# A change to a kernel

A Trainium2 kernel in raw Bass. Each change is traced through the code before it is run; then its result is given, and at the end why.

## The inputs

From the reference program:

~~~python
kernel_name = 'mk_metaformer_d1_conv_nchw256_r2_1e14a9'
~~~

The reference program's inputs, by name, type and shape:

~~~text
x: float32 [32, 128, 56, 56]
L0_conv_w: float32 [128, 128, 3, 3]
L0_conv_b: float32 [128]
L0_conv_gamma: float32 [128]
L0_conv_beta: float32 [128]
L0_ffn_attention_mask: float32 [8, 1, 1, 2048]
L0_ffn_wr: float32 [128, 1]
L0_ffn_br: float32 [1]
L0_ffn_w1: float32 [128, 512]
L0_ffn_b1: float32 [512]
L0_ffn_w2: float32 [512, 128]
L0_ffn_b2: float32 [128]
~~~

## The kernel

This version passes the check below.

~~~python
import numpy as np
import concourse.bass as bass
from concourse import mybir
from contextlib import ExitStack
C = 128
SIDE = 56
TOK = SIDE * SIDE
ROWS = 8
T = ROWS * SIDE
NCH = TOK // T
TAPS = 9
PAD = SIDE + 2
TILE = 112
NT = TOK // TILE
TPG = T // TILE
HID = 512
NB = HID // C
TOP = max(1, int(0.5 * TOK)) - 1
HALF = (NCH + 1) // 2
CAND = 16
COLS = 32
NQ = C // COLS
SUB = C // CAND
SLEN = TOK // SUB
ROUNDS = 8
MR_ROWS, MR_COLS = 98, 32
EPS = 1e-5
PIECES = 3
T_SCALE = 1024.0
W_TOP = 2.0 ** 14
K_ID, K_CEN, K_STRI, K_TRIU, K_ONES, K_CAND, K_CIDX, K_MHALF, K_END = (
    0, 128, 256, 384, 416, 544, 560, 561, 561 + NT)
def constants():
    t = np.zeros((C, K_END), np.float32)
    p, q = np.arange(C)[:, None], np.arange(C)[None, :]
    t[:, K_ID:K_ID + C] = p == q
    t[:, K_CEN:K_CEN + C] = (p == q) - 1.0 / C
    t[:, K_CAND:K_CAND + CAND - 1] = p % CAND == q[:, 1:CAND]
    t[:, K_STRI:K_STRI + C] = p < q
    t[:, K_TRIU:K_TRIU + MR_COLS] = p <= q[:, :MR_COLS]
    t[:, K_ONES:K_ONES + C] = 1.0
    t[:, K_CIDX] = np.arange(C) % CAND
    t[:, K_MHALF:K_END] = -0.5
    return t
POS = 2 * NB * NCH
RELU_AT = [9, 10, 21, 29, 34, 42, 50]
TRANSPOSE_AT = [1, 3, 4, 5, 9, 10, 11]
VAR_AT = 11
STAT_AT = 23
NORM_AT = [31, 39, 51, 54, 63, 72, 74]
BASE_AT = [35, 42, 54, 58, 65, 74, 83]
ROUTER_AT = [26]
COUNT_AT = [36, 39, 43, 46, 50, 53, 56, 61]
MASK_AT = 67
SCAN_AT = 68
OUT_AT = [25, 28, 31, 34, 38, 44, 49]
GATE_OUT_AT = 17
ROWS_AT = 24
def block_kernel(nc, consts, x_in, cw_in, cb_in, gamma_in, beta_in, wr_in, br_in, w1_in, b1_in,
                 w2_in, b2_in, out, n_img):
    f32, f32r = mybir.dt.float32, mybir.dt.float32r
    bf16, f16, i32 = mybir.dt.bfloat16, mybir.dt.float16, mybir.dt.int32
    ALU = mybir.AluOpType
    ACT = mybir.ActivationFunctionType
    AX = mybir.AxisListType
    x_v = x_in.rearrange("b c h w -> (b c) (h w)")
    out_v = out.rearrange("b c h w -> (b c) (h w)")
    y_dram = nc.dram_tensor("y_int", [n_img * C, TOK], f16).ap()
    g_dram = nc.dram_tensor("gate_row", [n_img, TOK], f32).ap()
    w_dram = nc.dram_tensor("w_row", [n_img, TOK], f32).ap()
    with ExitStack() as ctx:
        def sb(name, shape, dt):
            return ctx.enter_context(nc.sbuf_tensor(name, shape, dt))
        def sem(name):
            return ctx.enter_context(nc.semaphore(name))
        kt = sb("kt", [C, K_END], f32)
        ident = kt[:, K_ID:K_ID + C]
        centre_r = sb("centre_r", [C, C], f32r)
        ones_b = sb("ones_b", [C, C], bf16)
        cwT = sb("cwT", [C, TAPS, C], bf16)
        w1_h = sb("w1_h", [C, HID], f16)
        w1_l = sb("w1_l", [C, HID], f16)
        w1_s = sb("w1_s", [C, HID], f32)
        w2_c = sb("w2_c", [C, NB, C], f32)
        b1c = sb("b1c", [C, NB], f32)
        cols = sb("cols", [C, 8], f32)
        cb_c, gamma_c, beta_c, b2_c, wr_c, br_c = (cols[:, i:i + 1] for i in range(6))
        wsel_h = sb("wsel_h", [C, 2 * COLS], f16)
        wsel_l = sb("wsel_l", [C, 2 * COLS], f16)
        wr_s = sb("wr_s", [C, 1], f32)
        norms = sb("norms", [C, 2], f32)
        roots = sb("roots", [C, 2], f32)
        up = sb("up", [C, 2], f32)
        undo = sb("undo", [C, 2], f32)
        sm = sb("sm", [C, 32], f32)
        (bound, abs_sum, bn_ve, bn_r, mean_y, bias_d) = (sm[:, i:i + 1] for i in range(6))
        half = sm[:, 6:8]
        squares = sm[:, 8:10]
        wmean = sm[:, 16:16 + TAPS]
        bn_mv = sm[:, 26:28]
        ident_b = sb("ident_b", [C, C], bf16)
        steps = sb("steps", [C, ROUNDS], f32)
        candc = sb("candc", [C, ROUNDS], f32)
        neg_b = sb("neg_b", [C, 1], f32)
        cand0 = sb("cand0", [C, 1], f32)
        alpha = sb("alpha", [C, 1], f32)
        bn_s = sb("bn_s", [C, 1], f32)
        bn_t = sb("bn_t", [C, 1], f32)
        xb = [sb(f"xb{b}", [C, TOK], f32) for b in range(2)]
        y16 = [sb(f"y16{b}", [C, TOK], f16) for b in range(2)]
        base = [sb(f"base{b}", [C, TOK], f32) for b in range(2)]
        yo = [sb(f"yo{b}", [C, TOK], f32) for b in range(2)]
        th = sb("th", [C, TOK], f16)
        tl = sb("tl", [C, TOK], f16)
        sg = [yo[b][:, 0:PAD * PAD // 2].bitcast(bf16).rearrange("p (r w) -> p r w", w=PAD) for b in range(2)]
        bnst = base[0][:, 0:n_img * NCH * 6].rearrange("p (g s) -> p g s", s=6)
        xh = [sb(f"xh{b}", [C, T], f32r) for b in range(2)]
        xl = [sb(f"xl{b}", [C, T], f32r) for b in range(2)]
        zr = [sb(f"zr{b}", [C, T], f32) for b in range(2)]
        ur = [sb(f"ur{b}", [C, T], f32) for b in range(2)]
        tr = [sb(f"tr{b}", [C, T], f32) for b in range(2)]
        hs = [sb(f"hs{b}", [C, NB, T], f32) for b in range(2)]
        cw, cwc = (o[:, TOK - C * TAPS:TOK] for o in yo)
        cwa = base[1][:, 0:C * TAPS]
        cws = base[1][:, C * TAPS:C * TAPS * 3 // 2].bitcast(bf16).rearrange("o (t i) -> o t i", i=C)
        w1_f = base[1][:, 2 * C * TAPS:2 * C * TAPS + HID]
        rows = sb("rows", [C, TOK], bf16)
        st = sb("st", [TILE, NT, 6], f32)
        stw = sb("stw", [TILE, 6, NT], f32)
        rm = sb("rm", [TILE, 2, NT], f32)
        rms = sb("rms", [NT, PIECES, 2, TILE], bf16)
        rrest = sb("rrest", [NT, 2, TILE], f32)
        wrow = sb("wrow", [C, T], f32)
        wse = sb("wse", [C, SLEN], f32)
        junk = sb("junk", [C, SLEN], bf16)
        wk = sb("wk", [MR_ROWS, MR_COLS], f32)
        mk = sb("mk", [MR_ROWS, 8, MR_COLS], f32)
        gate_all = sb("gate_all", [C, TOK], f32)
        et = sb("et", [MR_COLS, MR_ROWS], f32)
        srch = sb("srch", [C, 8], f32)
        lo_c, cand_c, rowg_c, rowe_c, off_c, idx_c = (srch[:, i:i + 1] for i in range(6))
        cnt_c = sb("cnt_c", [C, 1], f16)
        cand_sel = sb("cand_sel", [C, CAND - 1], f16)
        reached = sb("reached", [C, CAND - 1], f32)
        ps = ctx.enter_context(nc.psum_tensor("ps", [C, 8, 512], f32))
        H_BANK, Y_BANK, T_BANK, BC0, BC1 = 0, 4, 5, 6, 7
        CEN_BANK, CONV_BANK = 0, 2
        ties_sb = mk[:, 2, :]
        cnt_ps = ps[:, T_BANK, 0:CAND - 1]
        off_ps = ps[0:MR_ROWS, T_BANK, T:T + 1]
        cw_loaded = sem("cw_loaded")
        kt_loaded = sem("kt_loaded")
        x0_begun = sem("x0_begun")
        params_in = sem("params_in")
        prep = sem("prep")
        prep_pool = sem("prep_pool")
        squares_ready = sem("squares_ready")
        squares_summed = sem("squares_summed")
        bound_ready = sem("bound_ready")
        bound_rooted = sem("bound_rooted")
        cw_centred = sem("cw_centred")
        abs_summed = sem("abs_summed")
        cw_signed = sem("cw_signed")
        cw_transposed = sem("cw_transposed")
        tables_ready = sem("tables_ready")
        var_bn_ready = sem("var_bn_ready")
        bn_rooted = sem("bn_rooted")
        cw_ready = sem("cw_ready")
        border_clear = sem("border_clear")
        x_in_s = [sem(f"x_in{b}") for b in range(2)]
        xh_ready = sem("xh_ready")
        split_ready = sem("split_ready")
        centred = sem("centred")
        signed = sem("signed")
        conv_done = sem("conv_done")
        y_copied = sem("y_copied")
        bn_taken = sem("bn_taken")
        y_saved = [sem(f"y_saved{b}") for b in range(2)]
        coef_ready = sem("coef_ready")
        xy_in = [[sem(f"xy_in{b}_{part}") for part in range(2)] for b in range(2)]
        relu_ready = sem("relu_ready")
        x1_ready = sem("x1_ready")
        transposed = sem("transposed")
        stats_taken = sem("stats_taken")
        stat_step = sem("stat_step")
        var_ready = sem("var_ready")
        rstd_ready = sem("rstd_ready")
        mr_ready = sem("mr_ready")
        stat_rows = sem("stat_rows")
        rms_h = sem("rms_h")
        rms_ready = sem("rms_ready")
        norm_rows_in = sem("norm_rows_in")
        bc_stats = sem("bc_stats")
        u_ready = sem("u_ready")
        t_ready = sem("t_ready")
        base_ready = sem("base_ready")
        th_ready = sem("th_ready")
        tl_ready = sem("tl_ready")
        w_done = sem("w_done")
        w_taken = sem("w_taken")
        w_saved = sem("w_saved")
        w_search_in = sem("w_search_in")
        w_mask_in = sem("w_mask_in")
        part_counts = sem("part_counts")
        counts_summed = sem("counts_summed")
        search_step = sem("search_step")
        mask_step = sem("mask_step")
        ties_ready = sem("ties_ready")
        ties_t = sem("ties_t")
        ties_copied = sem("ties_copied")
        ties_scanned = sem("ties_scanned")
        gate_ready = sem("gate_ready")
        gate_saved = sem("gate_saved")
        gate_in = [sem(f"gate_in{part}") for part in range(2)]
        h_done = sem("h_done")
        h_ready = sem("h_ready")
        y_done = sem("y_done")
        y_taken = sem("y_taken")
        gated = sem("gated")
        out_ready = sem("out_ready")
        out_saved = [sem(f"out_saved{b}") for b in range(2)]
        def wait_count(eng, semaphore, value):
            if not (isinstance(value, int) and value <= 0):
                eng.wait_ge(semaphore, value)
        def pairs(eng, body, first, last, lo, hi):
            for n in range(lo, first):
                body(n, n % 2)
            turns = (last - first) // 2
            with eng.Fori(0, turns) as k:
                body(k * 2 + first, first % 2)
                body(k * 2 + (first + 1), (first + 1) % 2)
            for n in range(first + 2 * turns, hi):
                body(n, n % 2)
        def is_int(n):
            return isinstance(n, int)
        def has(n, low=0, high=n_img):
            return not is_int(n) or low <= n < high
        def cut(t, c, size=T):
            return t[:, c * size:(c + 1) * size]
        LOW_PART_AT = [p + 1 for p in NORM_AT]
        def due(table, shift, n, b, pos):
            steps = [table] if is_int(table) else table
            found = []
            for at, m, mb in ((pos, n + shift, (b + shift) % 2), (pos + POS, n + shift - 1, (b + shift + 1) % 2)):
                if at in steps and has(m):
                    found.append((m, mb, steps.index(at)))
            return found
        def done(table, shift, n, pos):
            steps = [table] if is_int(table) else table
            if is_int(n):
                return sum((m - shift) * POS + p < n * POS + pos for m in range(n_img) for p in steps)
            return (n + shift) * len(steps) + (sum(p < pos for p in steps) - sum(p - POS >= pos for p in steps))
        MASK_STEPS = 5
        PART = (slice(0, HALF * T), slice(HALF * T, TOK))
        P1 = (1, n_img - 1)
        P2 = (3, n_img - 3)
        block = ctx.enter_context(nc.Block())
        @block.sync
        def _(sp):
            sp.dma_start(cw, cw_in.rearrange("o i h w -> o (i h w)")).then_inc(cw_loaded, 16)
            sp.dma_start(xb[0][:, 0:HALF * T], x_v[0:C, 0:HALF * T]).then_inc(x0_begun, 16)
            sp.dma_start(xb[0][:, HALF * T:TOK], x_v[0:C, HALF * T:TOK]).then_inc(x_in_s[0], 16)
            sp.dma_start(xb[1][:, :], x_v[C:2 * C, :]).then_inc(x_in_s[1], 16)
            sp.dma_start(w1_f, w1_in).then_inc(params_in, 16)
            sp.dma_start(w2_c[:, :, :], w2_in.rearrange("(n p) d -> p n d", p=C)).then_inc(params_in, 16)
            for i, p in enumerate((cb_in, gamma_in, beta_in, b2_in)):
                sp.dma_start(cols[:, i:i + 1], p.rearrange("(c a) -> c a", a=1)).then_inc(params_in, 16)
            sp.dma_start(wr_c, wr_in).then_inc(params_in, 16)
            sp.dma_start(br_c, br_in.rearrange("(a n) -> a n", a=1).to_broadcast([C, 1])).then_inc(params_in, 16)
            for j in range(NB):
                sp.dma_start(b1c[:, j:j + 1], b1_in[j * C:(j + 1) * C].rearrange("(c a) -> c a", a=1)
                             ).then_inc(params_in, 16)
            def load_x(n, b, part):
                sp.dma_start(xb[b][:, PART[part]], x_v[bass.ds(n * C, C), PART[part]]).then_inc(xy_in[b][part], 16)
            def load_y(n, b, part):
                sp.dma_start(y16[b][:, PART[part]], y_dram[bass.ds(n * C, C), PART[part]]
                             ).then_inc(xy_in[b][part], 16)
            def phase1(n, b):
                sp.wait_ge(split_ready, (n + 1) * NCH)
                if has(n + 2):
                    sp.dma_start(xb[b][:, :], x_v[bass.ds((n + 2) * C, C), :]).then_inc(x_in_s[b], 16)
                else:
                    for part in range(2):
                        load_x(n + 2 - n_img, b, part)
                sp.wait_ge(y_copied, (n + 1) * NCH)
                sp.dma_start(y_dram[bass.ds(n * C, C), :], y16[b][:, :]).then_inc(y_saved[b], 16)
            pairs(sp, phase1, 1, n_img - 2, 0, n_img)
            for b in range(2):
                sp.wait_ge(y_saved[b], 16 * (n_img // 2))
                sp.wait_ge(bn_taken, (n_img - 1 + b) * NCH)
                for part in range(2):
                    load_y(b, b, part)
            def store(n, b, part):
                sp.wait_ge(out_ready, n * NCH + (HALF, NCH)[part])
                sp.dma_start(out_v[bass.ds(n * C, C), PART[part]], yo[b][:, PART[part]]).then_inc(out_saved[b], 16)
            def phase2(n, b):
                if has(n + 2, 2):
                    sp.wait_ge(base_ready, n * NCH + HALF)
                    load_x(n + 2, b, 0)
                    load_y(n + 2, b, 0)
                if has(n - 1):
                    sp.wait_ge(gate_ready, n)
                    sp.dma_start(g_dram[bass.ds(n - 1, 1), :].rearrange("a (r t) -> (a r) t", t=MR_COLS),
                                 mk[:, 5, :]).then_inc(gate_saved, 16)
                if has(n + 1):
                    sp.wait_ge(rms_ready, n + 2)
                    for s in range(PIECES):
                        sp.dma_start(rows[s:s + 1, :].rearrange("a (j p) -> a j p", p=TILE),
                                     rms[:, s, 0, :]).then_inc(norm_rows_in, 16)
                if has(n):
                    sp.wait_ge(w_taken, n + 1)
                    for part in range(2):
                        count = min(NQ, NCH - part * NQ)
                        sp.dma_start(w_dram[bass.ds(n, 1), part * NQ * T:(part * NQ + count) * T]
                                     .rearrange("a (c t) -> (a c) t", t=T),
                                     wrow[part:part + (count - 1) * COLS + 1:COLS, :]).then_inc(w_saved, 16)
                    sp.wait_ge(w_saved, (n + 1) * 32)
                    w_n = w_dram[bass.ds(n, 1), :]
                    sp.dma_start(wse[:, :], w_n.rearrange("a (s t) -> s a t", s=SUB).to_broadcast([SUB, CAND, SLEN])
                                 ).then_inc(w_search_in, 16)
                    sp.dma_start(wk[:, :], w_n.rearrange("a (r t) -> (a r) t", t=MR_COLS)).then_inc(w_mask_in, 16)
                if has(n + 2, 2):
                    sp.wait_ge(base_ready, (n + 1) * NCH)
                    load_x(n + 2, b, 1)
                    load_y(n + 2, b, 1)
                if has(n - 1):
                    store(n - 1, 1 - b, 0)
                    store(n - 1, 1 - b, 1)
            pairs(sp, phase2, *P2, -2, n_img + 1)
            for b in range(2):
                sp.wait_ge(out_saved[b], 32 * (n_img // 2))
        @block.gpsimd
        def _(pool):
            for b in range(2):
                nc.gpsimd.memset(sg[b], 0.0).then_inc(border_clear, 1)
            nc.gpsimd.memset(wsel_h[:, :], 0.0).then_inc(prep_pool, 1)
            nc.gpsimd.memset(wsel_l[:, :], 0.0).then_inc(prep_pool, 1)
            pool.wait_ge(bound_ready, 1)
            nc.gpsimd.tensor_tensor(roots[:, :], norms[:, :], half, ALU.pow).then_inc(bound_rooted, 1)
            pool.wait_ge(var_bn_ready, 1)
            nc.gpsimd.tensor_tensor(bn_r, bn_ve, kt[:, K_MHALF:K_MHALF + 1], ALU.pow).then_inc(bn_rooted, 1)
            def residual(n, b, c):
                pool.wait_ge(relu_ready, n * NCH + c + 1)
                nc.gpsimd.tensor_tensor(cut(xb[b], c), cut(xb[b], c), zr[(b + c) % 2][:, :],
                                        ALU.add).then_inc(x1_ready, 1)
            def low_part(n, b, c):
                pool.wait_ge(th_ready, n * NCH + c + 1)
                nc.gpsimd.tensor_tensor(cut(tl, c), tr[(b + c) % 2][:, :], cut(th, c),
                                        ALU.subtract).then_inc(tl_ready, 1)
            def add_base(m, b, c):
                g = m * NCH + c
                pool.wait_ge(gated, g + 1)
                pool.wait_ge(base_ready, g + 1)
                nc.gpsimd.tensor_tensor(cut(yo[b], c), cut(yo[b], c), cut(base[b], c),
                                        ALU.add).then_inc(out_ready, 1)
            def phase2(n, b):
                for pos in range(POS):
                    for m, mb, _ in due(VAR_AT + 1, 1, n, b, pos):
                        pool.wait_ge(var_ready, m + 1)
                        nc.gpsimd.tensor_tensor(rm[:, 0, :], stw[:, 5, :], kt[0:TILE, K_MHALF:K_END],
                                                ALU.pow).then_inc(rstd_ready, 1)
                    for m, mb, c in due(RELU_AT, 2, n, b, pos):
                        residual(m, mb, c)
                    for m, mb, c in due(LOW_PART_AT, 1, n, b, pos):
                        if has(m - 1):
                            pool.wait_ge(h_done, ((m - 1) * NCH + c + 1) * NB)
                            pool.wait_ge(w_done, m)
                        low_part(m, mb, c)
                    for m, mb, c in due([p + 1 for p in OUT_AT], -1, n, b, pos):
                        add_base(m, mb, c)
            pairs(pool, phase2, *P2, -2, n_img + 1)
        @block.scalar
        def _(act):
            act.dma_start(kt[:, :], consts).then_inc(kt_loaded, 16)
            act.wait_ge(cw_centred, 1)
            nc.scalar.activation(cwa, cwc, ACT.Abs, accum_out=abs_sum).then_inc(abs_summed, 1)
            nc.scalar.activation(cws, cwc.rearrange("o (i t) -> o t i", t=TAPS),
                                 ACT.Sign).then_inc(cw_signed, 1)
            for t in range(TAPS):
                act.wait_ge(cw_transposed, t + 1)
                nc.scalar.activation(cwT[:, t, :], ps[:, t % 2, 0:C // 2].bitcast(bf16),
                                     ACT.Copy).then_inc(cw_ready, 1)
            def sign(n, b, c):
                g = n * NCH + c
                act.wait_ge(centred, g + 1)
                if c == 0:
                    if has(n - 2):
                        act.wait_ge(conv_done, (n - 1) * NCH)
                    if is_int(n) and n < 2:
                        act.wait_ge(border_clear, n + 1)
                bank = CEN_BANK + (b + c) % 2
                nc.scalar.activation(sg[b][:, 1 + c * ROWS:1 + (c + 1) * ROWS, 1:1 + SIDE],
                                     ps[:, bank, 0:T].rearrange("p (r w) -> p r w", w=SIDE),
                                     ACT.Sign).then_inc(signed, 1)
            for c in range(NCH):
                sign(0, 0, c)
            def phase1(n, b):
                for c in range(NCH):
                    act.wait_ge(conv_done, n * NCH + c + 1)
                    if c == 0 and has(n - 2):
                        act.wait_ge(y_saved[b], (n - b) * 8)
                        act.wait_ge(bn_taken, (n - 1) * NCH)
                    nc.scalar.activation(cut(y16[b], c), ps[:, CONV_BANK + (b + c) % 2, 0:T],
                                         ACT.Copy).then_inc(y_copied, 1)
                    if has(n + 1):
                        sign(n + 1, 1 - b, c)
            pairs(act, phase1, 3, n_img - 1, 0, n_img)
            act.wait_ge(coef_ready, 2)
            def phase2(n, b):
                for pos in range(POS):
                    slot, j = divmod(pos, 2 * NB)
                    if j < NB and has(n):
                        g = n * NCH + slot
                        act.wait_ge(h_done, g * NB + j + 1)
                        if j == 0:
                            wait_count(act, y_done, g - 1)
                        nc.scalar.activation(hs[(b + slot) % 2][:, j, :], ps[:, H_BANK + j, 0:T],
                                             ACT.Gelu_apprx_tanh, bias=b1c[:, j:j + 1],
                                             scale=undo[:, 1:2]).then_inc(h_ready, 1)
                    if j == 2 * NB - 1 and (has(n) and slot > 0 or slot == 0 and has(n - 1)):
                        c = (slot - 1) % NCH
                        m, mb = (n, b) if slot > 0 else (n - 1, 1 - b)
                        act.wait_ge(y_done, m * NCH + c + 1)
                        if c == 0 and has(m - 2):
                            act.wait_ge(out_saved[mb], (m - mb) * 16)
                        nc.scalar.activation(cut(yo[mb], c), ps[:, Y_BANK, 0:T], ACT.Identity,
                                             bias=b2_c).then_inc(y_taken, 1)
                    for m, mb, _ in due(ROWS_AT, 1, n, b, pos):
                        act.wait_ge(rms_ready, m + 1)
                        for s in range(PIECES):
                            act.dma_start(rows[32 + s:33 + s, :].rearrange("a (j p) -> a j p", p=TILE),
                                          rms[:, s, 1, :]).then_inc(norm_rows_in, 16)
                    for m, mb, _ in due(GATE_OUT_AT, -1, n, b, pos):
                        act.wait_ge(gate_saved, (m + 1) * 16)
                        if has(m - 1):
                            act.wait_ge(gated, m * NCH)
                        for part in range(2):
                            act.dma_start(gate_all[:, PART[part]], g_dram[bass.ds(m, 1), PART[part]]
                                          .to_broadcast([C, (HALF, NCH - HALF)[part] * T])).then_inc(gate_in[part], 16)
                    for m, mb, c in due(RELU_AT, 2, n, b, pos):
                        if c in (0, HALF):
                            act.wait_ge(xy_in[mb][c // HALF], (m - mb) * 16 + 32)
                        wait_count(act, x1_ready, m * NCH + c - 1)
                        nc.scalar.activation(zr[(mb + c) % 2][:, :], cut(y16[mb], c), ACT.Relu,
                                             bias=bn_t[:, :], scale=bn_s[:, :]).then_inc(relu_ready, 1)
                    for m, mb, c in due(LOW_PART_AT, 1, n, b, pos):
                        if has(m - 1):
                            act.wait_ge(h_done, ((m - 1) * NCH + c + 1) * NB)
                            act.wait_ge(w_done, m)
                        act.wait_ge(t_ready, m * NCH + c + 1)
                        nc.scalar.activation(cut(th, c), tr[(mb + c) % 2][:, :], ACT.Copy).then_inc(th_ready, 1)
            pairs(act, phase2, *P2, -2, n_img + 1)
        @block.vector
        def _(dve):
            done = [0]
            def link(ins):
                done[0] += 1
                ins.then_inc(prep, 1)
                dve.wait_ge(prep, done[0])
            V = nc.vector
            dve.wait_ge(kt_loaded, 16)
            V.tensor_copy(ident_b[:, :], ident).then_inc(tables_ready, 1)
            V.tensor_copy(centre_r[:, :], kt[:, K_CEN:K_CEN + C]).then_inc(tables_ready, 1)
            def split(n, b, c):
                g = n * NCH + c
                if is_int(n) and n == 0:
                    if c in (0, HALF):
                        dve.wait_ge(x_in_s[0] if c else x0_begun, 16)
                elif c == 0:
                    dve.wait_ge(x_in_s[b], (n - b) * 8 + 16)
                wait_count(dve, centred, g - 1)
                V.tensor_copy(xh[(b + c) % 2][:, :], cut(xb[b], c)).then_inc(xh_ready, 1)
            def split_low(n, b, c):
                dve.wait_ge(xh_ready, n * NCH + c + 1)
                V.tensor_tensor(xl[(b + c) % 2][:, :], cut(xb[b], c), xh[(b + c) % 2][:, :].bitcast(f32),
                                ALU.subtract).then_inc(split_ready, 1)
            dve.wait_ge(cw_loaded, 16)
            link(V.tensor_reduce(wmean, cw.rearrange("o (i t) -> o t i", t=TAPS), AX.X, ALU.add))
            link(V.tensor_scalar(wmean, wmean, 1.0 / C, None, ALU.mult))
            cw3 = cw.rearrange("o (i t) -> o i t", t=TAPS)
            cwc3 = cwc.rearrange("o (i t) -> o i t", t=TAPS)
            for t in range(TAPS):
                last = V.tensor_scalar(cwc3[:, :, t], cw3[:, :, t], wmean[:, t:t + 1], -1.0, ALU.subtract, ALU.max)
            link(last)
            V.tensor_scalar(cwc, cwc, 1.0, None, ALU.min).then_inc(cw_centred, 1)
            for c in range(NCH):
                split(0, 0, c)
                split_low(0, 0, c)
            def batch_stats(n, b, c):
                g = n * NCH + c
                dve.wait_ge(y_copied, g + 1)
                V.bn_stats(bnst[:, bass.ds(g, 1), :], cut(y16[b], c)).then_inc(bn_taken, 1)
            def phase1(n, b):
                for c in range(NCH):
                    if has(n + 1):
                        split(n + 1, 1 - b, c)
                        split_low(n + 1, 1 - b, c)
                    if c:
                        batch_stats(n, b, c - 1)
                    elif has(n - 1):
                        batch_stats(n - 1, 1 - b, NCH - 1)
            phase1(0, 0)
            dve.wait_ge(params_in, 16 * N_PARAMS)
            V.tensor_copy(cand_sel[:, :], kt[:, K_CAND:K_CAND + CAND - 1])
            V.tensor_copy(ones_b[:, :], kt[:, K_ONES:K_ONES + C])
            V.memset(half, 0.5)
            V.tensor_tensor(squares[:, 0:1], wr_c, wr_c, ALU.mult)
            link(V.tensor_tensor(w1_s[:, :], w1_f, w1_f, ALU.mult))
            V.tensor_reduce(squares[:, 1:2], w1_s[:, :], AX.X, ALU.add).then_inc(squares_ready, 1)
            phase1(1, 1)
            dve.wait_ge(squares_summed, 1)
            link(V.tensor_scalar(norms[:, :], ps[:, BC0, 0:2], float(C), 1e-30, ALU.mult, ALU.add))
            V.tensor_scalar(norms[:, 1:2], norms[:, 1:2], 1.0 / C, None, ALU.mult).then_inc(bound_ready, 1)
            phase1(2, 0)
            dve.wait_ge(bound_rooted, 1)
            link(V.tensor_scalar(undo[:, :].bitcast(i32), roots[:, :].bitcast(i32), 0x7F800000, None,
                                 ALU.bitwise_and))
            link(V.tensor_scalar(undo[:, :], undo[:, :], 1.0 / W_TOP, None, ALU.mult))
            link(V.reciprocal(up[:, :], undo[:, :]))
            V.tensor_scalar(undo[:, :], undo[:, :], 1.0 / T_SCALE, None, ALU.mult)
            V.tensor_scalar(w1_s[:, :], w1_f, up[:, 1:2], None, ALU.mult)
            link(V.tensor_scalar(wr_s[:, :], wr_c, up[:, 0:1], None, ALU.mult))
            dve.wait_ge(prep_pool, 2)
            V.tensor_copy(w1_h[:, :], w1_s[:, :])
            link(V.tensor_copy(wsel_h[:, COLS:COLS + 1], wr_s[:, :]))
            V.tensor_tensor(w1_l[:, :], w1_s[:, :], w1_h[:, :], ALU.subtract)
            link(V.tensor_tensor(wsel_l[:, COLS:COLS + 1], wr_s[:, :], wsel_h[:, COLS:COLS + 1], ALU.subtract))
            link(V.scalar_tensor_tensor(lo_c, br_c, -1.0, br_c, ALU.mult, ALU.max))
            link(V.tensor_tensor(bound, roots[:, 0:1], lo_c, ALU.add))
            link(V.tensor_scalar(bound.bitcast(i32), bound.bitcast(i32), 0x7F800000, None, ALU.bitwise_and))
            link(V.tensor_scalar(neg_b[:, :], bound, -2.0, None, ALU.mult))
            for r in range(ROUNDS):
                last = V.tensor_scalar(steps[:, r:r + 1], neg_b[:, :], -2.0 / CAND ** (r + 1), None, ALU.mult)
            link(last)
            link(V.tensor_scalar(candc[:, :], steps[:, :], kt[:, K_CIDX:K_CIDX + 1], None, ALU.mult))
            link(V.tensor_tensor(cand0[:, :], neg_b[:, :], candc[:, 0:1], ALU.add))
            pairs(dve, phase1, 3, n_img - 1, 3, n_img)
            batch_stats(n_img - 1, (n_img - 1) % 2, NCH - 1)
            dve.wait_ge(bn_taken, n_img * NCH)
            link(V.bn_aggr(bn_mv, bnst[:, :, :]))
            dve.wait_ge(abs_summed, 1)
            link(V.tensor_scalar(alpha[:, :], abs_sum, 1.0 / (C * TAPS), None, ALU.mult))
            link(V.scalar_tensor_tensor(mean_y, bn_mv[:, 0:1], alpha[:, :], cb_c, ALU.mult, ALU.add))
            link(V.tensor_scalar(bn_ve, bn_mv[:, 1:2], alpha[:, :], alpha[:, :], ALU.mult, ALU.mult))
            V.tensor_scalar(bn_ve, bn_ve, EPS, None, ALU.add).then_inc(var_bn_ready, 1)
            link(V.tensor_tensor(bias_d, cb_c, mean_y, ALU.subtract))
            dve.wait_ge(bn_rooted, 1)
            link(V.tensor_tensor(bn_r, bn_r, gamma_c, ALU.mult))
            V.tensor_tensor(bn_s[:, :], bn_r, alpha[:, :], ALU.mult).then_inc(coef_ready, 1)
            V.scalar_tensor_tensor(bn_t[:, :], bias_d, bn_r, beta_c, ALU.mult, ALU.add).then_inc(coef_ready, 1)
            def tile_stats(m, c):
                dve.wait_ge(transposed, m * NCH + c + 1)
                for i in range(TPG):
                    last = V.bn_stats(st[:, c * TPG + i, :], ps[0:TILE, BC0 + c % 2, i * C:(i + 1) * C])
                last.then_inc(stats_taken, 1)
            STAT_STEPS = 6
            mean2, dif, m2sum, sq, var_c, ve_c = (stw[:, i, :] for i in range(6))
            def link_stat(ins, m, j):
                ins.then_inc(stat_step, 1)
                dve.wait_ge(stat_step, m * STAT_STEPS + j)
            def token_variance(m):
                dve.wait_ge(stats_taken, (m + 1) * NCH)
                V.tensor_tensor(mean2, st[:, :, 1], st[:, :, 4], ALU.add)
                link_stat(V.tensor_tensor(dif, st[:, :, 1], st[:, :, 4], ALU.subtract), m, 1)
                V.tensor_tensor(m2sum, st[:, :, 2], st[:, :, 5], ALU.add)
                link_stat(V.tensor_tensor(sq, dif, dif, ALU.mult), m, 2)
                link_stat(V.scalar_tensor_tensor(var_c, sq, C / 4.0, m2sum, ALU.mult, ALU.add), m, 3)
                V.tensor_scalar(ve_c, var_c, 1.0 / C / T_SCALE ** 2, EPS / T_SCALE ** 2, ALU.mult,
                                ALU.add).then_inc(var_ready, 1)
            def mean_over_std(m):
                dve.wait_ge(rstd_ready, m + 1)
                V.scalar_tensor_tensor(rm[:, 1, :], mean2, 0.5, rm[:, 0, :], ALU.mult, ALU.mult).then_inc(mr_ready, 1)
            def split_stats(m):
                dve.wait_ge(stat_rows, m + 1)
                src = ps[0:NT, BC0, 0:2 * C].rearrange("j (q p) -> j q p", q=2)[:, :, 0:TILE]
                link_stat(V.tensor_copy(rms[:, 0, :, :], src), m, 4)
                link_stat(V.tensor_tensor(rrest[:, :, :], src, rms[:, 0, :, :], ALU.subtract), m, 5)
                link_stat(V.tensor_copy(rms[:, 1, :, :], rrest[:, :, :]), m, 6)
                V.tensor_tensor(rms[:, 2, :, :], rrest[:, :, :], rms[:, 1, :, :], ALU.subtract).then_inc(rms_ready, 1)
            def scale_tokens(m, b, c):
                g = m * NCH + c
                ring = (b + c) % 2
                dve.wait_ge(bc_stats, 2 * g + 1)
                V.tensor_tensor(ur[ring][:, :], cut(xb[b], c), ps[:, BC0, 0:T], ALU.mult).then_inc(u_ready, 1)
            def centre_tokens(m, b, c):
                g = m * NCH + c
                ring = (b + c) % 2
                dve.wait_ge(bc_stats, 2 * g + 2)
                dve.wait_ge(u_ready, g + 1)
                wait_count(dve, th_ready, g - 1)
                wait_count(dve, tl_ready, g - 1)
                V.tensor_tensor(tr[ring][:, :], ur[ring][:, :], ps[:, BC1, 0:T], ALU.subtract).then_inc(t_ready, 1)
            def token_base(m, b, c):
                g = m * NCH + c
                ring = (b + c) % 2
                dve.wait_ge(t_ready, g + 1)
                if has(m - 2):
                    dve.wait_ge(out_ready, (m - 2) * NCH + c + 1)
                V.scalar_tensor_tensor(cut(base[b], c), tr[ring][:, :], 1.0 / T_SCALE, cut(xb[b], c), ALU.mult,
                                       ALU.add).then_inc(base_ready, 1)
            def take_router(n):
                dve.wait_ge(w_done, n + 1)
                if has(n - 1):
                    dve.wait_ge(w_saved, n * 32)
                V.tensor_scalar(wrow[:, :], ps[:, T_BANK, 0:T], undo[:, 0:1], br_c,
                                ALU.mult, ALU.add).then_inc(w_taken, 1)
            SEARCH_STEPS = 3 * ROUNDS - 1
            def count_above(n, r):
                if r == 0:
                    dve.wait_ge(w_search_in, (n + 1) * 16)
                else:
                    dve.wait_ge(search_step, n * SEARCH_STEPS + 3 * r)
                with nc.allow_low_precision(reason="integers up to SLEN"):
                    V.tensor_scalar(junk[:, :], wse[:, :], cand0[:, :] if r == 0 else cand_c, None, ALU.is_ge,
                                    ALU.add, accum_out=cnt_c[:, :]).then_inc(part_counts, 1)
            def choose(n, r):
                dve.wait_ge(counts_summed, n * ROUNDS + r + 1)
                V.tensor_scalar(reached[:, :], cnt_ps, float(TOP), None, ALU.is_ge, ALU.add,
                                accum_out=idx_c).then_inc(search_step, 1)
            def raise_end(n, r):
                dve.wait_ge(search_step, n * SEARCH_STEPS + 3 * r + 1)
                V.tensor_scalar(lo_c, idx_c, steps[:, r:r + 1], neg_b[:, :] if r == 0 else lo_c,
                                ALU.mult, ALU.add).then_inc(search_step, 1)
            def next_candidate(n, r):
                dve.wait_ge(search_step, n * SEARCH_STEPS + 3 * r + 2)
                if r + 1 < ROUNDS:
                    V.tensor_scalar(cand_c, lo_c, candc[:, r + 1:r + 2], None, ALU.add).then_inc(search_step, 1)
            above, at_least, ties, keep, chosen, gate = (mk[:, i, :] for i in range(6))
            R = slice(0, MR_ROWS)
            def link_mask(ins, n, j):
                ins.then_inc(mask_step, 1)
                dve.wait_ge(mask_step, n * MASK_STEPS + j)
            def find_ties(n):
                dve.wait_ge(w_mask_in, (n + 1) * 16)
                V.tensor_scalar(at_least, wk[:, :], lo_c[R, :], 0.0, ALU.subtract, ALU.is_ge)
                link_mask(V.tensor_scalar(above, wk[:, :], lo_c[R, :], steps[R, ROUNDS - 1:ROUNDS],
                                          ALU.subtract, ALU.is_ge), n, 1)
                link_mask(V.tensor_tensor(ties, at_least, above, ALU.subtract), n, 2)
                V.tensor_reduce(rowg_c[R, :], above, AX.X, ALU.add)
                V.tensor_reduce(rowe_c[R, :], ties, AX.X, ALU.add).then_inc(ties_ready, 1)
            def copy_ties(n):
                dve.wait_ge(ties_t, n + 1)
                V.tensor_copy(et[:, :], ps[0:MR_COLS, T_BANK, 0:MR_ROWS])
                V.tensor_copy(off_c[R, :], off_ps).then_inc(ties_copied, 1)
            def gates(n):
                dve.wait_ge(ties_scanned, n + 1)
                dve.wait_ge(ties_copied, n + 1)
                link_mask(V.tensor_scalar(keep, ps[R, T_BANK, C:C + MR_COLS], off_c[R, :], float(TOP),
                                          ALU.add, ALU.is_le), n, 3)
                link_mask(V.tensor_tensor(keep, keep, ties, ALU.mult), n, 4)
                link_mask(V.tensor_tensor(chosen, above, keep, ALU.add), n, 5)
                if has(n - 1):
                    dve.wait_ge(gate_saved, n * 16)
                V.tensor_tensor(gate, chosen, wk[:, :], ALU.mult).then_inc(gate_ready, 1)
            def apply_gate(m, b, c):
                g = m * NCH + c
                dve.wait_ge(gate_in[c // HALF], (m + 1) * 16)
                dve.wait_ge(y_taken, g + 1)
                V.tensor_tensor(cut(yo[b], c), cut(yo[b], c), cut(gate_all, c), ALU.mult).then_inc(gated, 1)
            def phase2(n, b):
                for pos in range(POS):
                    at = (n, b, pos)
                    rounds = due(COUNT_AT, 0, *at)
                    for m, mb, r in rounds:
                        choose(m, r)
                    for m, mb, _ in due(COUNT_AT[0] - 1, 0, *at):
                        count_above(m, 0)
                    for m, mb, _ in due(MASK_AT, 0, *at):
                        copy_ties(m)
                    for m, mb, _ in due(SCAN_AT, 0, *at):
                        gates(m)
                    for m, mb, c in due(TRANSPOSE_AT, 1, *at):
                        tile_stats(m, c)
                    for m, mb, c in due(NORM_AT, 1, *at):
                        scale_tokens(m, mb, c)
                    for m, mb, r in rounds:
                        raise_end(m, r)
                    for m, mb, c in due([p + 1 for p in NORM_AT], 1, *at):
                        centre_tokens(m, mb, c)
                    for m, mb, _ in due(STAT_AT - 1, 1, *at):
                        mean_over_std(m)
                    for m, mb, c in due(OUT_AT, -1, *at):
                        apply_gate(m, mb, c)
                    for m, mb, r in rounds:
                        next_candidate(m, r)
                    for m, mb, _ in due(ROUTER_AT[-1] + 1, 0, *at):
                        take_router(m)
                    for m, mb, _ in due(VAR_AT, 1, *at):
                        token_variance(m)
                    for m, mb, _ in due(STAT_AT, 1, *at):
                        split_stats(m)
                    for m, mb, c in due(BASE_AT, 1, *at):
                        token_base(m, mb, c)
                    for m, mb, r in rounds:
                        if r + 1 < ROUNDS:
                            count_above(m, r + 1)
                        else:
                            find_ties(m)
            pairs(dve, phase2, *P2, -1, n_img + 1)
        @block.tensor
        def _(pe):
            M = nc.tensor.matmul
            pe.wait_ge(tables_ready, 2)
            pe.wait_ge(cw_signed, 1)
            for t in range(TAPS):
                wait_count(pe, cw_ready, t - 1)
                nc.tensor.transpose(ps[:, t % 2, 0:C // 2].bitcast(bf16), cws[:, t, :],
                                    ident_b[:, :]).then_inc(cw_transposed, 1)
            pe.wait_ge(cw_ready, TAPS)
            def centre(n, b, c):
                g = n * NCH + c
                pe.wait_ge(split_ready, g + 1)
                wait_count(pe, signed, g - 1)
                bank = ps[:, CEN_BANK + (b + c) % 2, 0:T]
                M(bank, centre_r[:, :], xh[(b + c) % 2][:, :], start=True, stop=False)
                M(bank, centre_r[:, :], xl[(b + c) % 2][:, :], start=False, stop=True).then_inc(centred, 1)
            def conv(n, b, c):
                g = n * NCH + c
                pe.wait_ge(signed, n * NCH + min(c + 2, NCH))
                wait_count(pe, y_copied, g - 1)
                bank = ps[:, CONV_BANK + (b + c) % 2, 0:T].rearrange("p (r w) -> p r w", w=SIDE)
                for t in range(TAPS):
                    dy, dx = divmod(t, 3)
                    last = M(bank, cwT[:, t, :], sg[b][:, c * ROWS + dy:c * ROWS + dy + ROWS, dx:dx + SIDE],
                             start=t == 0, stop=t == TAPS - 1)
                last.then_inc(conv_done, 1)
            for c in range(NCH):
                centre(0, 0, c)
            def phase1(n, b):
                for c in range(NCH):
                    conv(n, b, c)
                    if has(n + 1):
                        centre(n + 1, 1 - b, c)
            phase1(0, 0)
            pe.wait_ge(squares_ready, 1)
            M(ps[:, BC0, 0:2], kt[:, K_ONES:K_ONES + C], squares, start=True, stop=True).then_inc(squares_summed, 1)
            pairs(pe, phase1, *P1, 1, n_img)
            pe.wait_ge(y_copied, n_img * NCH)
            pe.wait_ge(bn_taken, n_img * NCH)
            def transposes(m, b, c, n, pos):
                pe.wait_ge(x1_ready, m * NCH + c + 1)
                wait_count(pe, t_ready if c % 2 else u_ready, done(NORM_AT, 1, n, pos))
                if c > 1:
                    pe.wait_ge(stats_taken, m * NCH + c - 1)
                for i in range(TPG):
                    lo = c * T + i * TILE
                    last = nc.tensor.transpose(ps[0:TILE, BC0 + c % 2, i * C:(i + 1) * C], xb[b][:, lo:lo + TILE], ident)
                last.then_inc(transposed, 1)
            def router(n, b, part):
                chunks = range(part * NQ, min(NCH, (part + 1) * NQ))
                pe.wait_ge(tl_ready, n * NCH + chunks[-1] + 1)
                if part == 0 and has(n - 1):
                    pe.wait_ge(mask_step, (n - 1) * MASK_STEPS + 3)
                for i, (w, t) in enumerate(((wsel_h, th), (wsel_h, tl), (wsel_l, th))):
                    for q, c in enumerate(chunks):
                        last = M(ps[q * COLS:(q + 1) * COLS, T_BANK, 0:T], w[:, COLS - part:2 * COLS - part], cut(t, c),
                                 start=part == 0 and i == 0, stop=c + NQ >= NCH and i == 2)
                if part == 1:
                    last.then_inc(w_done, 1)
            def rows_of_stats(m, n, pos):
                pe.wait_ge(mr_ready, m + 1)
                wait_count(pe, u_ready, done(NORM_AT, 1, n, pos))
                for q in range(2):
                    last = nc.tensor.transpose(ps[0:NT, BC0, q * C:q * C + TILE], rm[:, q, :],
                                               ident[0:TILE, 0:TILE])
                last.then_inc(stat_rows, 1)
            def spread_stats(m, b, c, n, pos):
                g = m * NCH + c
                if c == 0:
                    pe.wait_ge(norm_rows_in, (m + 1) * 2 * PIECES * 16)
                wait_count(pe, u_ready, g)
                wait_count(pe, stats_taken, done(TRANSPOSE_AT, 1, n, pos + 1))
                wait_count(pe, rms_ready, done(STAT_AT, 1, n, pos + 1))
                M(ps[:, BC0, 0:T], ones_b[0:PIECES, :], cut(rows[0:PIECES, :], c), start=True, stop=True).then_inc(bc_stats, 1)
                wait_count(pe, t_ready, g)
                M(ps[:, BC1, 0:T], ones_b[32:32 + PIECES, :], cut(rows[32:32 + PIECES, :], c), start=True, stop=True).then_inc(bc_stats, 1)
            def hidden(n, b, c, j):
                g = n * NCH + c
                if j == 0:
                    pe.wait_ge(tl_ready, g + 1)
                wait_count(pe, h_ready, (g - 1) * NB + j + 1)
                bank = ps[:, H_BANK + j, 0:T]
                blk = slice(j * C, (j + 1) * C)
                M(bank, w1_h[:, blk], cut(th, c), start=True, stop=False)
                M(bank, w1_h[:, blk], cut(tl, c), start=False, stop=False)
                M(bank, w1_l[:, blk], cut(th, c), start=False, stop=True).then_inc(h_done, 1)
            def output(n, b, c, j):
                g = n * NCH + c
                if j == 0:
                    wait_count(pe, y_taken, g)
                first, final = j == 0, j == NB - 1
                bank = ps[:, Y_BANK, 0:T]
                pe.wait_ge(h_ready, g * NB + j + 1)
                last = M(bank, w2_c[:, j, :], hs[(b + c) % 2][:, j, :], start=first, stop=final)
                if j == NB - 1:
                    last.then_inc(y_done, 1)
            def sum_counts(n, r):
                pe.wait_ge(part_counts, n * ROUNDS + r + 1)
                if r == 0:
                    pe.wait_ge(w_taken, n + 1)
                M(cnt_ps, cnt_c[:, :].to_broadcast([C, C]), cand_sel[:, :], start=True,
                  stop=True).then_inc(counts_summed, 1)
            def transpose_ties(n):
                pe.wait_ge(ties_ready, n + 1)
                R = slice(0, MR_ROWS)
                nc.tensor.transpose(ps[0:MR_COLS, T_BANK, 0:MR_ROWS], ties_sb, ident[R, R])
                M(off_ps, kt[R, K_ONES:K_ONES + MR_ROWS], rowg_c[R, :], start=True, stop=False)
                M(off_ps, kt[R, K_STRI:K_STRI + MR_ROWS], rowe_c[R, :], start=False, stop=True).then_inc(ties_t, 1)
            def scan_ties(n):
                pe.wait_ge(ties_copied, n + 1)
                M(ps[0:MR_ROWS, T_BANK, C:C + MR_COLS], et[:, :], kt[0:MR_COLS, K_TRIU:K_TRIU + MR_COLS],
                  start=True, stop=True).then_inc(ties_scanned, 1)
            def phase2(n, b):
                for pos in range(POS):
                    c, j = divmod(pos, 2 * NB)
                    if j < NB and has(n):
                        hidden(n, b, c, j)
                    if j >= NB and c > 0 and has(n):
                        output(n, b, c - 1, j - NB)
                    if j >= NB and c == 0 and has(n - 1):
                        output(n - 1, 1 - b, NCH - 1, j - NB)
                    at = (n, b, pos)
                    for m, mb, c in due(TRANSPOSE_AT, 1, *at):
                        transposes(m, mb, c, n, pos)
                    for m, mb, _ in due(ROUTER_AT, 0, *at):
                        for part in range(2):
                            router(m, mb, part)
                    for m, mb, r in due(COUNT_AT, 0, *at):
                        sum_counts(m, r)
                    for m, mb, _ in due(MASK_AT, 0, *at):
                        transpose_ties(m)
                    for m, mb, _ in due(SCAN_AT, 0, *at):
                        scan_ties(m)
                    for m, mb, _ in due(STAT_AT, 1, *at):
                        rows_of_stats(m, n, pos)
                    for m, mb, c in due(NORM_AT, 1, *at):
                        spread_stats(m, mb, c, n, pos)
            pairs(pe, phase2, *P2, -1, n_img + 1)
N_PARAMS = 12
_INS = ["x", "L0_conv_w", "L0_conv_b", "L0_conv_gamma", "L0_conv_beta", "L0_ffn_wr", "L0_ffn_br",
        "L0_ffn_w1", "L0_ffn_b1", "L0_ffn_w2", "L0_ffn_b2"]
def kernel(**inputs):
    import concourse.bacc as _bacc
    from concourse.bass_utils import run_bass_kernel_spmd as _run
    nc = _bacc.Bacc("TRN2", target_bir_lowering=False, num_devices=1)
    arrays = {"consts": constants()}
    for name in _INS:
        arrays[name] = np.ascontiguousarray(inputs[name])
    args = [nc.dram_tensor(name, a.shape, mybir.dt.from_np(a.dtype), kind="ExternalInput").ap()
            for name, a in arrays.items()]
    shape = arrays["x"].shape
    args.append(nc.dram_tensor("result", shape, mybir.dt.float32, kind="ExternalOutput").ap())
    block_kernel(nc, *args, shape[0])
    r = _run(nc, [arrays], core_ids=[0])
    return r.results[0]["result"]
~~~

## The check

Each version is built for the chip and then run in the instruction-level simulator with its race detector on. The run must end, and the outputs must be finite and agree with the reference within bounds. A version can fail by a data race, a semaphore race, a deadlock, NaN or inf, wrong values, a read of memory that it has not written, or a refusal by the build. The simulator fills memory that was never written with NaN and refuses most reads of bytes that still belong to an earlier tile.

## Change 1, to the kernel above

~~~diff
--- before.py
+++ after.py
@@ -43,18 +43,18 @@
     t[:, K_MHALF:K_END] = -0.5
     return t
 POS = 2 * NB * NCH
-RELU_AT = [9, 10, 21, 29, 34, 42, 50]
+RELU_AT = [9, 14, 20, 28, 34, 41, 48]
 TRANSPOSE_AT = [1, 3, 4, 5, 9, 10, 11]
 VAR_AT = 11
 STAT_AT = 23
 NORM_AT = [31, 39, 51, 54, 63, 72, 74]
-BASE_AT = [35, 42, 54, 58, 65, 74, 83]
+BASE_AT = [40, 44, 54, 58, 65, 74, 83]
 ROUTER_AT = [26]
-COUNT_AT = [36, 39, 43, 46, 50, 53, 56, 61]
-MASK_AT = 67
-SCAN_AT = 68
-OUT_AT = [25, 28, 31, 34, 38, 44, 49]
-GATE_OUT_AT = 17
+COUNT_AT = [36, 41, 46, 52, 58, 63, 68, 72]
+MASK_AT = 76
+SCAN_AT = 79
+OUT_AT = [35, 39, 43, 47, 52, 57, 63]
+GATE_OUT_AT = 27
 ROWS_AT = 24
 def block_kernel(nc, consts, x_in, cw_in, cb_in, gamma_in, beta_in, wr_in, br_in, w1_in, b1_in,
                  w2_in, b2_in, out, n_img):
~~~

### Trace

1. The hunk alters position tables only.
 - RELU_AT moves chunks 1, 2, 3, 5 and 6: `zr`, `xb`, `relu_ready`, `x1_ready`.
 - BASE_AT moves chunks 0 and 1 to 40 and 44: `tr`, `base`, `base_ready`.
 - COUNT_AT spreads to 72: `cnt_ps` in T_BANK, `cnt_c`, `part_counts`, `counts_summed`, `search_step`.
 - MASK_AT goes from 67 to 76 and SCAN_AT from 68 to 79: T_BANK, `mk`, `et`, `mask_step`, `gate_ready`.
 - OUT_AT goes from [25..49] to [35, 39, 43, 47, 52, 57, 63]: `yo`, `gate_all`, `gated`, `out_ready`.
 - GATE_OUT_AT goes from 17 to 27: `gate_all`, `gate_in`.

2. Rule for positions. `POS = 2 * NB * NCH` = 2·4·7 = 56. `due` matches `(pos, n + shift)` and `(pos + POS, n + shift - 1)`. A table entry p below 56 with shift s runs for image m in trip n = m − s. An entry of 56 or more runs in trip n = m − s + 1, at p − 56.

3. RELU_AT has shift 2 and all its entries are below 56. Image m is handled in trip m − 2. Chunk 0 at 9 needs part 0 of the loads, and chunk 4 at 34 needs part 1. Sync issues part 1 in its own phase2(n), after `base_ready` reaches (n+1)·7. The last base of image n is at 83, which is trip n position 27. `w_taken` also comes at 27. Both precede 34. The ring `zr` is guarded by `wait_count(act, x1_ready, m * NCH + c - 1)`. Closed.

4. BASE_AT: does `tr` survive until its new read? Chunk 0 is written at NORM+1 = 32, read at 40, and its ring half is rewritten by chunk 2 at 52. Chunk 1 is written at 40, read at 44, and rewritten at 55. All are on the Vector queue: `dve.wait_ge(t_ready, g + 1)` orders the read after the write, and `dve.wait_ge(u_ready, g + 1)` in `centre_tokens` orders the rewrite, since `scale_tokens` of the rewriting chunk (51, 54), which it waits for, is issued after that read. `base` is reused from image m−2 under `out_ready, (m - 2) * NCH + c + 1`. In trip n the adds for n−1 come at 36, 40, 44, 48, 53, 58 and 64, while bases for n+1 come at 40, 44, 54, 58, 65, 74 and 83. Each add has the earlier position, so this wait does not form a cycle.

5. COUNT_AT, shift 0. Rounds 4 to 7 at 58, 63, 68 and 72 fall in the next trip at 2, 7, 12 and 16. Mask comes at 20, scan at 23. Can the router of trip n at 26 overwrite T_BANK too early? It waits `mask_step, (n - 1) * MASK_STEPS + 3`, which is incremented by the first `keep` operation, the last reader of the bank. The gates run at 23 on both queues, before 26, so no cycle. `wse` and `wk` are reloaded after `w_taken` reaches n+1. Its increment comes from the Vector instruction at 27, behind the last count (issued at 12) and the gates (23). At shared positions 7 and 16 TensorE issues `sum_counts` before `spread_stats`, and Vector runs `choose` before `scale_tokens`. Same order, closed.

6. For the last image, n_img−1, the wrapped counts, mask and scan run in trip n_img. All engines run that trip: `pairs(..., n_img + 1)` excludes n_img+1 and includes n_img. These entries complete.

7. GATE_OUT_AT 27, shift −1. Image n−1 is broadcast in trip n after `gate_saved`. Vector gates it at 23 and sync then saves it. `act.wait_ge(gated, m * NCH)` with m = n−1 needs all of image n−2, whose last entry, 63, is at trip n position 7. 7 precedes 27. The first use of `gate_in` is at 35. Closed in the middle trips.

8. OUT_AT, middle trip. Image m chunks 0 to 4 run in trip m+1 at 35 to 52. Chunks 5 and 6 (57, 63) run in trip m+2 at 1 and 7, with the Pool adds at 2 and 8. Is `yo[b]` overwritten first? ScalarE writes chunk 0 of image m+2 at trip m+2 position 15, after `act.wait_ge(out_saved[mb], (m - mb) * 16)` for the then-current image. Sync stores after `out_ready`, complete at position 8. 8 precedes 15, so neither a race nor a steady-state cycle is seen.

9. OUT_AT, last image m = n_img−1. By step 2, entries 57 and 63 with shift −1 need trip n = m + 2 = n_img + 1. Vector runs `pairs(dve, phase2, *P2, -1, n_img + 1)`, whose tail is `range(first + 2 * turns, hi)`. The last trip is n_img. There, at position 1, `due` forms m = n + shift − 1 = n_img − 2, so chunk 5 of the previous image is gated. Image n_img−1 matches only positions 35, 39, 43, 47 and 52. Does another trip or a tail after the loop issue the remaining two? Nothing follows `pairs` on Vector or Pool.

10. Pool, same arithmetic: `due([p + 1 for p in OUT_AT], -1, ...)` gives 58 and 64, also in the absent trip n_img+1. So `out_ready` ends at 7·n_img − 2. `gated` ends at the same value.

11. The consumer: sync phase2(n_img) calls `store(n_img - 1, 1 - b, 0)`, which waits (n_img−1)·7 + 4 and passes. It then calls `store(n_img - 1, 1 - b, 1)`, which waits (n_img−1)·7 + 7 = 7·n_img. The semaphore stops 2 short. The old table's largest entry was 49, with its add at 50, so both fitted within trip n_img. The missing increments are not supplied elsewhere: `out_ready` is incremented only in `add_base`.

12. Weighing. The race checks in steps 3 to 8 close on explicit waits, so no earlier race is expected. The missing gate and add for chunks 5 and 6 of the last image are certain on every schedule. They would be wrong output, but the run does not reach its end: sync waits for `out_ready` for ever. The forecast is a hang at the final store.

Verdict before the run: it deadlocks (chance of passing: 3 in 100).

### Result

The version deadlocked.

~~~text
DeadlockException: Deadlock detected!
simulate(): machine quiescent with 5 timeline(s) still parked — deadlock:
  The program has branches, so an instruction said to be still to come may never run.
  Core 0: SP is stuck at I-419 (DMACopy, kernel.py:295): out_ready (Sem175) is 222 and must be >= 224. Everything found on this core that adds to it has run; PL I-1066 (TensorTensor, kernel.py:354) is the last in program order.
  Core 0: PE is stuck at I-8751 (EventSemaphore, just after kernel.py:811): barrier_Pool_Activation_PE_DVE_SP_release (Sem97) is 0 and must be >= 1. PL I-8758 (EventSemaphore) would add 4, but comes 1 instruction after I-8757, where PL is stuck.
  Core 0: DVE is stuck at I-8753 (EventSemaphore, just after kernel.py:659): barrier_Pool_Activation_PE_DVE_SP_release (Sem97) is 0 and must be >= 1. PL I-8758 (EventSemaphore) would add 4, but comes 1 instruction after I-8757, where PL is stuck.
  Core 0: ACT is stuck at I-8749 (EventSemaphore, just after kernel.py:438): barrier_Pool_Activation_PE_DVE_SP_release (Sem97) is 0 and must be >= 1. PL I-8758 (EventSemaphore) would add 4, but comes 1 instruction after I-8757, where PL is stuck.
  Core 0: PL is stuck at I-8757 (EventSemaphore, just after kernel.py:354): barrier_Pool_Activation_PE_DVE_SP_gather (Sem96) is 3 and must be >= 4. SP I-8754 (Drain, just after kernel.py:295) would add 1, but comes 3 instructions after I-419, where SP is stuck.
~~~

## Trying a fix

Steps 9 to 11 found this fault. SP's I-419 is the second `store`: `out_ready` stands at 222 = 32·7 − 2 and must reach 224. PL's I-1066 is `add_base`. `OUT_AT` needs all entries, and their adds one later, below 56; no other table misses its last trip.

~~~diff
--- before.py
+++ after.py
@@ -54,5 +54,5 @@
 MASK_AT = 76
 SCAN_AT = 79
-OUT_AT = [35, 39, 43, 47, 52, 57, 63]
+OUT_AT = [35, 39, 43, 47, 52, 53, 54]
 GATE_OUT_AT = 27
 ROWS_AT = 24
~~~

Chunks 5 and 6 are gated at 53 and 54 and added at 54 and 55, so trip n_img issues all seven and `out_ready` reaches 224. The gate broadcast at 27 still precedes 35. Bases of image n+1 at 40, 44, 54 and later follow the adds they wait for. The other moved tables stay. The denser tail adds no wait, and the failed run reached the last store without a race, so a hidden second fault is unlikely. Chance of passing: 94 in 100.

The patched version passed the check.

The run confirms that both missing gates and adds are issued and the final store completes; it was simulated, not run on a chip. The patch cures the fault and keeps every other moved table. It gives up only the wrap of the last two `OUT_AT` entries into the next trip. Raising the bound of the Vector and Pool `pairs` loops to `n_img + 2` would keep that wrap; no run tried it.

## Why change 1 failed

The rule comes from `due` and the loop bounds. An entry wraps once it reaches `POS`, and a wrapped entry of shift -1 belongs to trip m+2, past the last trip for the last image. Before the change the largest `OUT_AT` entry and its add stayed inside the trip, which protected the last image.

A chip would hang too, because no instruction supplies the increments. The debugging page of the Trainium skill names unsatisfiable semaphore waits as a cause of hangs.

The trace in hindsight. The forecast of a hang was right. Steps 9, 10 and 11 decided it and hold. The run got as far as the last store, which agrees with steps 4, 7 and 8 finding no cycle in the middle trips. The deadlock alone did not prove the race checks of steps 3 to 8. The patched version then passed with the other moved tables in place, which supports those checks, though its last two output chunks run at other positions than the ones traced.

To carry over. When positions in a software-pipelined schedule table move, check each entry, with its shift and any +1, against the trip length. A wrapped entry runs one trip later, also for the last image, and the loop's upper bound must include that trip.
